# A change to a kernel

A Trainium2 kernel in raw Bass. Each change is traced through the code before it is run; then its result is given, and at the end why.

## The inputs

From the reference program:

~~~python
kernel_name = 'mk_gnn_preln_d4_gnn_r16_2e2a41'
~~~

The reference program's inputs, by name, type and shape:

~~~text
x: float32 [625, 768]
src: int32 [10000]
dst: int32 [10000]
edge_type_3: int32 [10000]
node_type_3: int32 [625]
L0_gnn_W1: float32 [768, 2048]
L0_gnn_a1_src: float32 [4, 512]
L0_gnn_a1_dst: float32 [4, 512]
L0_gnn_b1: float32 [2048]
L0_gnn_W2: float32 [2048, 768]
L0_gnn_a2_src: float32 [1, 768]
L0_gnn_a2_dst: float32 [1, 768]
L0_gnn_b2: float32 [768]
L1_gnn_W1: float32 [768, 2048]
L1_gnn_att_src1: float32 [4, 512]
L1_gnn_att_dst1: float32 [4, 512]
L1_gnn_b1: float32 [2048]
L1_gnn_W2: float32 [2048, 768]
L1_gnn_att_src2: float32 [1, 768]
L1_gnn_att_dst2: float32 [1, 768]
L1_gnn_b2: float32 [768]
L2_gnn_node_emb: float32 [3, 128]
L2_gnn_w_rel1: float32 [3, 896, 896]
L2_gnn_w_root1: float32 [896, 896]
L2_gnn_b1: float32 [896]
L2_gnn_w_rel2: float32 [3, 896, 768]
L2_gnn_w_root2: float32 [896, 768]
L2_gnn_b2: float32 [768]
L2_gnn_w_rel3: float32 [3, 768, 768]
L2_gnn_w_root3: float32 [768, 768]
L2_gnn_b3: float32 [768]
L3_gnn_W1: float32 [768, 768]
L3_gnn_a_src1: float32 [8, 96]
L3_gnn_a_dst1: float32 [8, 96]
L3_gnn_b1: float32 [768]
L3_gnn_W2: float32 [768, 768]
L3_gnn_a_src2: float32 [1, 768]
L3_gnn_a_dst2: float32 [1, 768]
L3_gnn_b2: float32 [768]
~~~

## The kernel

This version passes the check below. Parts that the changes do not touch are left out, as marked.

~~~python
import numpy as np
import concourse.bass as bass
from concourse import mybir
from contextlib import ExitStack
F32, F32R, F16, BF16 = mybir.dt.float32, mybir.dt.float32r, mybir.dt.float16, mybir.dt.bfloat16
U16, I32 = mybir.dt.uint16, mybir.dt.int32
ALU, ACT, AX = mybir.AluOpType, mybir.ActivationFunctionType, mybir.AxisListType
N, D, E, R, TD = 625, 768, 10000, 3, 128
NT = 5
P = N // NT
NP = 628
HC = NP // 2
ET = E // P
EG = 2
NG = ET // EG
SLOTS = 2 * EG
KW = 125
NW = R * N // KW
NB = 16
SP2 = N + 1
BANK = 512
BANKS = 8
STAGED, SPLIT = 3 * 384, 5 * 384
LOADS = 4
WMAX = 384
SLOPE, EPS, ABSENT, FLOOR = 0.2, 1e-5, -1e37, -1e30
PASSES = ((0, 0), (0, 1), (1, 0))
EARLY_K = 4
FIRST_MATRIX = {3: ("project", 3, 0, 384)}
EXACT = 4096.0
CLONES = 2
GAT_HEADS = {0: (4, 512), 1: (4, 512), 3: (8, 96)}
RGCN_IN = {1: 7, 2: 7, 3: 6}
RGCN_CHUNKS = {1: ((0, 384), (384, 256), (640, 256)), 2: ((0, 384), (384, 384)), 3: ((0, 384), (384, 384))}
SCRATCH = 512
class Signals:
    def __init__(self, sems, known):
        self.sems, self.known, self.counts, self.seen = sems, known, dict.fromkeys(sems, 0), {}
    def up(self, name, *key, by=1):
        self.counts[name] += by
        self.seen[key] = (name, self.counts[name])
        return self.sems[name], by
    def same(self, key, *other):
        self.seen[other] = self.seen[key]
    def at(self, *key):
        name, value = self.known.get(key, (next(iter(self.sems)), 1))
        return self.sems[name], value
def groups(w):
    return ((0, 4, 256), (4, 1, 256)) if w <= 256 else ((0, 2, BANK), (2, 2, BANK), (4, 1, BANK))
def tick(l, h, t, lag=3):
    if t == 0:
        yield ("mask_rows", l, h, 0)
    if 0 <= t < NT:
        yield ("score_rows", l, h, t)
    if t + 1 < NT:
        yield ("mask_rows", l, h, t + 1)
    if 1 <= t <= NT:
        yield ("softmax", l, h, t - 1)
    if lag <= t < NT + lag:
        yield ("attention_T", l, h, t - lag)
def rows_of(s):
    yield ("rows", s)
    yield ("rows_lo", s)
    yield ("dots", s)
def wide_heads(l):
    heads = 4
    def chunk(h, i):
        return ("project", l, 2 * h + i, 256)
    def scored(h, d):
        yield ("mask_rows", l, h, d)
        yield ("score_rows", l, h, d)
        if d:
            yield ("softmax", l, h, d - 1)
    if l == 0:
        tiles = [(h, i, k) for h, i in ((0, 0), (0, 1), (1, 0)) for k in range(6)]
        def k_tile():
            h, i, k = tiles.pop(0)
            yield ("part", chunk(h, i), k, k + 1)
            yield ("split", chunk(h, i), k + 1)
            if h == 0 and k == 5:
                yield ("rows", chunk(h, i))
# ... lines 82 to 180 left out
def gat_steps(l):
    heads, dh = GAT_HEADS[l]
    if l == 3:
        yield ("project", l, 0, 384)
        yield from rows_of(("project", l, 0, 384))
        yield ("part", ("project", l, 1, 384), 0, 2)
        yield from (("score_sum", l, 0), ("spread", l, 0), ("scores", l, 0), ("mask_rows", l, 0, 0))
        yield ("project", l, 1, 384)
        yield ("split", ("project", l, 1, 384), 1)
        for t in range(heads * NT + 3):
            h, d = t // NT, t % NT
            if h < heads:
                yield ("score_rows", l, h, d)
                if d == 1 and h + 1 < heads:
                    yield ("score_sum", l, h + 1)
                if d == NT - 1 and h + 1 < heads:
                    yield ("scores", l, h + 1)
            if t + 1 < heads * NT:
                yield ("mask_rows", l, (t + 1) // NT, (t + 1) % NT)
            if h > 1 and d == 2:
                yield ("elu_sum", l, h - 2, 0)
            if 0 < t <= heads * NT:
                yield ("softmax", l, (t - 1) // NT, (t - 1) % NT)
            if h > 1 and d == 2:
                yield ("elu_high", l, h - 2, 0)
            if t == 2:
                yield from rows_of(("project", l, 1, 384))
            if t >= 3:
                yield ("attention_T", l, (t - 3) // NT, (t - 3) % NT)
            if d == 2 and h + 1 < heads:
                yield ("spread", l, h + 1)
            if h and d == 4:
                yield ("aggregate", l, h - 1, 0)
            if h > 1 and d == 0:
                yield ("aggregate_rest", l, h - 2, 0)
            if h > 1 and d == 1:
                yield ("elu", l, h - 2, 0)
        h = heads - 1
        yield from (("aggregate", l, h, 0), ("aggregate_rest", l, h, 0), ("elu", l, h, 0), ("elu_sum", l, h, 0), ("elu_high", l, h, 0))
    else:
        yield from wide_heads(l)
    h = heads
    for c in range(3):
        yield ("project2", l, c, 256)
        yield from rows_of(("project2", l, c, 256))
    yield from (("score_sum", l, h), ("spread", l, h), ("scores", l, h))
    lag = 2 if l == 3 else 3
    for t in range(NT + lag):
        yield from tick(l, h, t, lag)
        if l == 1 and t == 5:
            yield ("split", ("relation", 1, 0, 0, 384), 0)
        if t >= 4:
            yield ("output", l, t - 4)
            if t > 4 and l != 3:
                yield ("norm_T", l + 1, t - 5)
    for d in range(NT + lag - 4, NT):
        yield ("output", l, d)
    if l != 3:
        yield ("norm_T", l + 1, NT - 2)
        yield ("norm_T", l + 1, NT - 1)
def rgcn_steps():
    yield ("embed",)
    for i in (1, 2, 3):
        for c, (f0, w) in enumerate(RGCN_CHUNKS[i]):
            for r in range(R):
                yield ("relation", i, c, r, w)
                yield ("rows", ("relation", i, c, r, w))
                yield ("rows_lo", ("relation", i, c, r, w))
                if i == 1 and c == 0:
                    if r == 0:
                        for k in range(R):
                            yield ("degrees", k)
                    for d in range(NT):
                        yield ("mean_T", r, d)
            if i < 3:
                for f in range(w // 128):
                    yield ("combine", i, c, f)
                    for r in range(R):
                        yield ("relation_sum", i, c, f, r)
            else:
                yield ("combine_rows", c)
                for d in range(NT):
                    yield ("combine_tile", c, d)
                    yield ("row_part", c, d)
                    if c and d:
                        yield ("norm_T", 3, d - 1)
    first = FIRST_MATRIX[3]
    yield ("early", first)
    yield ("norm_T", 3, NT - 1)
    yield ("late", first)
    yield ("split", first, 1)
def steps():
    yield ("split", ("project", 0, 0, 256), 0)
    yield ("touches",)
    for d in range(2):
        yield ("load_x", d)
    yield ("bounds",)
    for d in range(2, NT):
        yield ("load_x", d)
    for d in range(NT):
        yield ("norm_T", 0, d)
    yield from gat_steps(0)
    yield from gat_steps(1)
    yield from rgcn_steps()
    yield ("graph_again",)
    yield from gat_steps(3)
def weight_tiles(I):
    out, begun = {}, dict.fromkeys(FIRST_MATRIX.values(), EARLY_K)
    def begin(s, tiles):
        if s in FIRST_MATRIX.values():
            out["early", s] = tiles[:EARLY_K]
    for l, (heads, dh) in GAT_HEADS.items():
        w1, w2 = I[f"W1_{l}"], I[f"W2_{l}"]
        rows = 128 if l < 3 else 96
        for step in gat_steps(l):
            s, part = (step[1], step[2:]) if step[0] == "part" else (step, None)
            if s[0] == "project":
                c, w = s[2:]
                tiles = [(w1[128 * k:128 * k + 128, c * w:c * w + w], 128, w) for k in range(6)]
            if s[0] == "project2":
                c, w = s[2:]
                tiles = [(w2[rows * k:rows * k + rows, c * w:c * w + w], rows, w)
                         for k in range(heads * dh // rows)]
            if s[0] in ("project", "project2"):
                begin(s, tiles)
                k0, k1 = part or (begun.get(s, 0), len(tiles))
                out[step] = tiles[k0:k1]
                begun[s] = k1
    for s in rgcn_steps():
        if s[0] == "relation":
            _, i, c, r, w = s
            f0 = RGCN_CHUNKS[i][c][0]
            tiles = [(I[f"rel_{i}"][r, 128 * k:128 * k + 128, f0:f0 + w], 128, w) for k in range(RGCN_IN[i])]
            begin(s, tiles)
            out[s] = tiles[begun.get(s, 0):]
        if s[0] == "combine":
            _, i, c, f = s
            f0 = RGCN_CHUNKS[i][c][0] + 128 * f
            out[s] = [(I[f"root_{i}"][128 * k:128 * k + 128, f0:f0 + 128], 128, 128) for k in range(RGCN_IN[i])]
        if s[0] == "combine_rows":
            f0, w = RGCN_CHUNKS[3][s[1]]
            out[s] = [(I["root_3"][128 * k:128 * k + 128, f0:f0 + w], 128, w) for k in range(RGCN_IN[3])]
    return out, begun
def build(nc, I, out, known):
    ctx = ExitStack()
    with ctx:
        STEPS = list(steps())
# ... lines 328 to 338 left out
        def ring(columns):
            wide = next(first_tile[s] for s in STEPS if s[0] == "relation")
            at_col, before = [], []
            for n in range(len(W)):
                size = 256 if n < wide else WMAX
                i = (n if n < wide else n - wide) % (columns // size)
                at_col.append(i * size)
                over = [m for m in range(max(0, n - 16), n)
                        if at_col[m] < i * size + size and i * size < at_col[m] + (256 if m < wide else WMAX)]
                before.append(over[-1] if over else None)
            return at_col, before
        stage_col, stage_before = ring(STAGED)
        pair_col, pair_before = ring(SPLIT)
        def staged(n):
            _, rows, w = W[n]
            return stage[:rows, stage_col[n]:stage_col[n] + w]
        def pair(n, part, w=None):
            _, rows, width = W[n]
            return pairs[:rows, part, pair_col[n]:pair_col[n] + (w or width)]
# ... lines 358 to 387 left out
        sems = {n: ctx.enter_context(nc.semaphore(n)) for n in names + dmas}
        G = Signals(sems, known)
        up, at = G.up, G.at
        base = -(-nc.sbuf_base // 32) * 32
        def sb(name, shape, dt, off):
            off = -(-off // 32) * 32
            return nc.alloc_sbuf_tensor_at(name, shape, dt, offset=base + off)
        tile_b = 2 * NP * 4
        XB = sb("XB", [128, 7, 2, NP], F32R, 0)
        o1 = 7 * tile_b
        XA = sb("XA", [128, 9, 2, NP], F32R, o1)
        og = o1 + 9 * tile_b
        def sg(name, shape, dt, size):
            nonlocal og
            t = sb(name, shape, dt, og)
            og += -(-size // 32) * 32
            return t
        Hg = sg("Hg", [P, NT, 2, 1024], F32R, NT * 2 * 1024 * 4)
        AT = sg("AT", [P, NT, 2, NP], F32R, NT * 2 * NP * 4)
        oprob = og
        prob = sg("prob", [P, NT, NP], F32, NT * NP * 4)
        lnc = sg("lnc", [P, NT, NP], F32, NT * NP * 4)
        asb = sg("asb", [P, 2, NP], F32, 2 * NP * 4)
        ab = sg("ab", [P, 2, 2, WMAX], F32, 4 * WMAX * 4)
        mx = sg("mx", [P, NT], F32, 32)
        den = sg("den", [P, NT], F32, 32)
        rden = sg("rden", [P, NT], F32, 32)
        asp = sg("asp", [P, 2, 8, NT], F32, 2 * 8 * NT * 4)
        asq = sg("asq", [P, 2, NT], F32, 2 * NT * 4)
        ad8 = sg("ad8", [P, 2, NT], F32, 2 * NT * 4)
        asad = sg("asad", [P, 2, 2, NT], F32, 4 * NT * 4)
        b2b = sb("b2b", [P, D], F32, og)
        full = sg("full", [P, NT, 256], F32, NT * 1024)
        ojunk = og
        junk = sg("junk", [P, 2, WMAX], BF16, 4 * WMAX)
        cg_in = sb("cg_in", [P, NT, NP], U16, oprob)
        cw_again = sb("cw_again", [P, 2, NP], F32, oprob + NT * NP * 2)
        ol = o1 + 7 * tile_b
        MT = sb("MT", [128, R, NT, NP], F32R, ol); ol += R * NT * NP * 4
        Hl = sb("Hl", [128, NT, R, 2, WMAX], F32R, ol); ol += NT * R * 2 * WMAX * 4
        cr_in = sb("cr_in", [P, NT, R * N], U16, 0)
        mean = sb("mean", [P, NT, NP], F32, NT * R * N * 2)
        ol = oprob + 3 * tile_b + 2048
        def sl(name, shape, dt, size):
            nonlocal ol
            t = sb(name, shape, dt, ol)
            ol += -(-size // 32) * 32
            return t
        pick = sl("pick", [128, CLONES, NP], F32, CLONES * NP * 4)
        node32 = sl("node32", [128, NP], I32, NP * 4)
        degrees = sl("degrees", [128, R, NP], F32, R * NP * 4)
        scaled = sl("scaled", [128, 2, NP], F32, 2 * NP * 4)
# ... lines 440 to 442 left out
        def sc(name, shape, dt, size):
            nonlocal oc
            t = sb(name, shape, dt, oc)
            oc += -(-size // 32) * 32
            return t
        CW = R * N + 1
# ... lines 449 to 489 left out
        def sa(name, shape, dt, size):
            nonlocal oa
            t = sb(name, shape, dt, oa)
            oa += -(-size // 32) * 32
            return t
        stage = sa("stage", [128, STAGED], F32, STAGED * 4)
# ... lines 496 to 529 left out
        x_scr = nc.dram_tensor("x_scratch", [3, N, D], F32).ap()
        cr_scr = nc.dram_tensor("relation_counts", [N * R, N], U16).ap()
        deg_scr = nc.dram_tensor("relation_degrees", [N * R], F32).ap()
        cn_scr = nc.dram_tensor("edge_counts", [N, NP], U16).ap()
        ps = ctx.enter_context(nc.psum_tensor("ps", [128, BANKS * BANK], F32))
        fill_of, place, user = {}, [], {}
        def slot(q):
            s0 = place[q] * BANK
            return ps[:, s0:min(s0 + 2 * BANK, BANKS * BANK)]
        def halves(q, rows, n=HC):
            return slot(q).rearrange("p (c n) -> p c n", c=2)[:rows, :, :n]
        def pitched(q):
            return slot(q)[:P, :NT * 128].rearrange("p (j c) -> p j c", j=NT)[:, :, :P]
        def h2(ap):
            return ap.rearrange("p (c n) -> p c n", c=2)
        def source(s):
            if s[0] == "project":
                return [(XB, k, 128) for k in range(6)]
            if s[0] == "project2":
                if s[1] == 3:
                    return [(XA, k, 96) for k in range(8)]
                return [(XA, k, 128) if k < 9 else (XB, k - 9, 128) for k in range(16)]
            return [((XB if s[1] == 2 else XA), k, 128) for k in range(RGCN_IN[s[1]])]
        def source_ready(s, k):
            if s[0] == "project":
                return ("input lo", s[1], NT - 1)
            if s[0] == "project2":
                return ("x2 lo", s[1], k) if s[1] == 3 else ("x2 lo", s[1], k // 4, k % 4)
            if s[1] == 1:
                return ("embed lo",) if k == 6 else ("input lo", 2, NT - 1)
            c = next(c for c, (f0, w) in enumerate(RGCN_CHUNKS[s[1] - 1]) if f0 <= 128 * k < f0 + w)
            return ("stage lo", s[1] - 1, c, k - RGCN_CHUNKS[s[1] - 1][c][0] // 128)
        def row_dest(s, s0, n, part, w):
            if s[0] == "project":
                c0 = s[2] * w % 1024
                return Hg[:, s0:s0 + n, part, c0:c0 + w]
            if s[0] == "project2":
                return Hg[:, s0:s0 + n, part, s[2] * w:s[2] * w + w]
            return Hl[:rows_in(s, s0), s0:s0 + n, s[3], part, :w]
        def copied(s):
            return s[0] == "project" and s[-1] == 256
        def psum_rows(q, n, pitch, w, rows=P):
            return slot(q)[:rows, :n * pitch].rearrange("p (n c) -> p n c", n=n)[:, :, :w]
        def rows_in(s, t):
            return P + CLONES if s[0] == "relation" and t == NT - 1 else P
        def att_of(l, h):
            return XB if l == 3 and h % 2 else AT
        gat_projects = [s[1] for s in STEPS if s[0] == "rows" and s[1][0] in ("project", "project2")]
        narrow_projects = [s for s in gat_projects if s[0] == "project" and s[-1] == 256]
        def pieces(s):
            if s[0] == "project" and s[1] == 3:
                return [(4 * s[2] + i, 96 * i, 96) for i in range(4)]
            return [(s[2] if s[0] == "project2" else s[2] % 2, 0, s[3])]
        def last_piece(s):
            _, l, h = s
            heads = GAT_HEADS[l][0]
            if h == heads:
                return ("project2", l, 2, 256)
            return ("project", l, 2 * h + 1, 256) if l < 3 else ("project", l, h // 4, 384)
# ... lines 589 to 603 left out
        def agg_key(l, h, f):
            return (l, h, f) if l < 3 else (l, h)
        def x2_place(l, h, f):
            if l == 3:
                return XA, h
            i = 4 * h + f
            return (XA, i) if i < 9 else (XB, i - 9)
        block = ctx.enter_context(nc.Block())
        @block.tensor
        def _(pe):
# ... lines 614 to 631 left out
            for s in STEPS:
# ... lines 633 to 692 left out
                elif kind in ("attention_T", "mean_T"):
                    M = prob if kind == "attention_T" else mean
# ... lines 695 to 868 left out
                elif kind == "combine_tile":
# ... lines 870 to 876 left out
                        q = acquire("combine_tile", c, d, r, banks=1)
# ... lines 878 to 887 left out
        def _(sp):
            loaded, parted = [0], 0
            def load_weights(upto):
                while loaded[0] < min(upto, len(W)):
                    n = loaded[0]
                    ap = W[n][0]
                    if stage_before[n] is not None:
                        sp.wait_ge(*at("weights lo", stage_before[n]))
                    sp.dma_start(staged(n), ap).then_inc(
                        *up(f"weight_in{n % LOADS}", "weights in", n, by=16))
                    loaded[0] += 1
            sp.dma_start(gdst32[:, :], I["dst"]).then_inc(*up("edges_in", "targets in", by=16))
            sp.dma_start(edge32[:, :, :], I["edges"]).then_inc(*up("edges_in", "edges in", by=16))
            for s in STEPS:
                if s[0] == "count" and s[1] >= 0:
                    w = s[1]
                    sp.wait_ge(*at("relation counts", w))
                    sp.dma_start(cr_scr[KW * w:KW * w + KW, :], cr[:, w % 2, :N]).then_inc(
                        *up(f"counts_out{w % 2}", "counts out", w, by=16))
                    if w % 3 == 2:
                        d = w // 3
                        sp.wait_ge(*at("counts out", w))
                        sp.wait_ge(*at("counts out", w - 1))
                        sp.dma_start(cr_back[:, d, :].rearrange("p (r n) -> p r n", r=R),
                                     cr_scr[R * P * d:R * P * d + R * P, :].rearrange("(p r) n -> p r n", r=R)).then_inc(
# ... lines 913 to 920 left out
                if s[0] == "graph":
                    d = s[1]
                    sp.wait_ge(*at("edge counts", d))
                    sp.dma_start(cn_scr[P * d:P * d + P, :], cn[:, d % 2, :]).then_inc(
                        *up(f"graph_out{d % 2}", "graph out", d, by=16))
                parted = max(parted, split_limit(s))
                load_weights(next((n for n in range(len(W)) if stage_before[n] is not None and stage_before[n] >= parted),
                                  len(W)))
            for d in (NT - 2, NT - 1):
                sp.wait_ge(*at("graph out", d))
            for w in (NW - 2, NW - 1):
                sp.wait_ge(*at("counts out", w))
        @block.gpsimd
        def _(pool):
            split = [0]
            def split_lo(upto):
                while split[0] < min(upto, len(W)):
                    n = split[0]
                    pool.wait_ge(*at("weights hi", n))
                    nc.gpsimd.tensor_tensor(pair(n, 1), staged(n), pair(n, 0).bitcast(F32), ALU.subtract).then_inc(
                        *up("weights_lo", "weights lo", n))
                    split[0] += 1
# ... lines 943 to 954 left out
            def root(n):
# ... lines 956 to 968 left out
                nc.gpsimd.tensor_tensor(nb[:, b, :], nb[:, b, :], rstd[:, b, :], ALU.mult).then_inc(
                    *up("norm_scale", "norm shift", n))
            def log_mask(again, d, whole, b):
                pool.wait_ge(*at("log counts", again, d))
                nc.gpsimd.tensor_tensor(lnc[:, d, :N], lnc[:, d, :N], whole[:, b, :N], ALU.add).then_inc(
                    *up("log_mask", "mask", again, d))
            for s in STEPS:
# ... lines 976 to 985 left out
                    pool.wait_ge(*at("x in", i))
                    nc.gpsimd.tensor_tensor(xl[:, i % 2, :], xl[:, i % 2, :], b2b[:, :], ALU.add).then_inc(
                        *up("x_bias", "x and bias", i))
                elif kind == "graph":
                    d = s[1]
                    pool.wait_ge(*at("edge counts", d))
                    nc.gpsimd.tensor_scalar(lnc[:, d, :N], cn[:, d % 2, :N], 0.0, ABSENT, ALU.is_equal,
                                            ALU.mult).then_inc(*up("pool_step", "absent", False, d))
                    pool.wait_ge(*at("absent", False, d))
                    pool.wait_ge(*at("self loops", d))
                    nc.gpsimd.tensor_scalar(lnc[:, d, P * d:P * d + P], diag[:, d % 2, :], 0.0, ABSENT, ALU.is_equal,
                                            ALU.mult).then_inc(*up("pool_step", "absent self", d))
                    pool.wait_ge(*at("absent self", d))
                    log_mask(False, d, cw, 1 - d % 2)
                elif kind == "graph_again":
                    for d in range(NT):
                        log_mask(True, d, cw_again, d % 2)
                elif kind == "embed":
                    nc.gpsimd.iota(rii[:, :], pattern=[[0, 1]], base=0, channel_multiplier=1).then_inc(
                        *up("pool_step", "relation ids"))
                    nc.gpsimd.iota(node32[:, :], pattern=[[1, NP]], base=0, channel_multiplier=0).then_inc(
                        *up("pool_step", "node ids"))
                if s in norm_of:
                    root(norm_order[norm_of[s]])
        @block.scalar
        def _(act):
            A = nc.scalar.activation
            split = [0]
            def split_hi(upto):
                while split[0] < min(upto, len(W)):
                    n = split[0]
                    act.wait_ge(*at("weights in", n))
                    if pair_before[n] is not None:
                        act.wait_ge(*at("weights used", pair_before[n]))
                    A(pair(n, 0), staged(n), ACT.Copy).then_inc(
                        *up("weights_hi", "weights hi", n))
                    split[0] += 1
# ... lines 1023 to 1039 left out
            def load_vectors(i):
                s = gat_projects[i]
                if i >= 2:
                    act.wait_ge(*at("vectors read", i - 2))
                w = s[3]
                for v, name in enumerate(("a1", "a2")[s[0] == "project2"] + x for x in ("src", "dst")):
                    src = I[f"{name}_{s[1]}"][s[2] * w:s[2] * w + w]
                    act.dma_start(ab[:, i % 2, v, :w], src.partition_broadcast(P)).then_inc(
                        *up(f"att_vec{i % 2}", "vectors in", i, v, by=16))
            def store_x(i, ap, dst):
                act.dma_start(dst, ap).then_inc(*up(f"x_out{i % 2}", "x stored", i, by=16))
            def norm_rows(n, x_ap):
                b = n % 2
                act.wait_ge(*at("norm shift", n))
                l, d = norm_list[n]
                if l:
                    act.wait_ge(*at("filled", "norm_T", *norm_list[n - 1]))
                A(hn[:, :] if l else h_first[:, d], x_ap, ACT.Relu, bias=nb[:, b, :], scale=rstd[:, b, :]).then_inc(
                    *up("norm_rows", "norm rows", *norm_list[n]))
# ... lines 1059 to 1073 left out
            def log_self(d):
                b, wb = d % 2, 1 - d % 2
                act.wait_ge(*at("edge counts", d))
                if d >= 2:
                    act.wait_ge(*at("mask", False, d - 2))
                A(cw[:, wb, :N], cn[:, b, :N], ACT.Ln, bias=tiny[:, :]).then_inc(
                    *up("log_counts", "log edges", d))
                act.wait_ge(*at("self loops", d))
                act.wait_ge(*at("log edges", d))
                A(cw[:, wb, P * d:P * d + P], diag[:, b, :], ACT.Ln, bias=tiny[:, :]).then_inc(
                    *up("log_counts", "log counts", False, d))
            def log_counts(again, d, whole):
                act.wait_ge(*at("at least one", again, d))
                A(whole[:, d % 2, :N], whole[:, d % 2, :N], ACT.Ln).then_inc(
                    *up("log_counts", "log counts", again, d))
            def transposed_hi(s, dest, name):
                d = s[-1]
                act.wait_ge(*at("filled", *s))
                A(dest[:P, 0:NT, 0, P * d:P * d + P], pitched(fill_of[s]), ACT.Copy).then_inc(
                    *up("att_hi", name + " hi", *s[1:]))
            act.dma_start(b1t[:, :16], I["b1_0"]).then_inc(*up("bias_in", "b1 in", 0, by=16))
            for d in range(NT):
                act.dma_start(x_first[:, d], I["x"][P * d:P * d + P, :]).then_inc(
                    *up(f"x_first{d}", "x in", d, by=16))
            for s in STEPS:
# ... lines 1099 to 1106 left out
                elif kind == "count" and s[1] >= 0:
# ... lines 1108 to 1110 left out
                    if w >= 2:
                        act.wait_ge(*at("counts out", w - 2))
                    A(cr[:, w % 2, :].rearrange("p (c n) -> p c n", c=2), halves(q, P, SP2 // 2), ACT.Copy,
                      accum_out=deg[:, w:w + 1]).then_inc(*up("count_rows", "relation counts", w))
                    G.same(("relation counts", w), "free", q)
                elif kind == "graph":
                    log_self(s[1])
                elif kind == "norm_T":
                    l, d = s[1:]
                    X = XA if l == 2 else XB
# ... lines 1121 to 1162 left out
                elif kind == "attention_T":
# ... lines 1164 to 1173 left out
                    if (l, h, d) == (1, 4, NT - 1):
                        act.dma_start(nti[:, :], I["node_type"].partition_broadcast(R)).then_inc(
                            *up("small_in", "types in", by=16))
                        act.dma_start(emf[:, :], I["emb"]).then_inc(*up("small_in", "emb in", by=16))
                elif kind == "mean_T":
                    r, d = s[1:]
# ... lines 1180 to 1217 left out
                elif kind == "output":
                    l, d = s[1:]
                    i = xr[s]
                    if (l, d) == (1, 0):
                        act.wait_ge(*at("filled", "rows", ("project2", 1, 2, 256), 1))
                        act.wait_ge(*at("counts out", NW - 1))
                        act.wait_ge(*at("counts out", NW - 2))
                        act.dma_start(cr_in[:, :, :].rearrange("p t (r n) -> p t r n", r=R),
                                      cr_scr.rearrange("(t p r) n -> p t r n", p=P, r=R)).then_inc(
# ... lines 1227 to 1245 left out
                elif kind == "combine":
# ... lines 1247 to 1255 left out
                    else:
                        act.wait_ge(*at("stage lo", *combine_list[n - 2][1:]))
                    A(h2(rl[:, n % 2, :]), halves(q, 128), ACT.Identity, bias=b1t[:, bcol:bcol + 1]).then_inc(
                        *up("stage_root", "stage root", *s[1:]))
                    G.same(("stage root", *s[1:]), "free", q)
                elif kind == "relation_sum":
                    _, i, c, f, r = s
                    if r == R - 1:
                        act.wait_ge(*at("stage sum", i, c, f))
                        X, xi = (XB if i == 1 else XA), RGCN_CHUNKS[i][c][0] // 128 + f
                        n = combine_order["combine", i, c, f]
                        A(X[:, xi, 0, :], rl[:, n % 2, :], ACT.Relu).then_inc(*up("x2_hi", "stage hi", i, c, f))
                elif kind == "combine_rows":
                    if s[1] == 0:
                        act.wait_ge(*at("stage lo", 2, 1, 2))
                        act.dma_start(b3b[:, :], I["b3_3"].partition_broadcast(P)).then_inc(
                            *up("bias2_in", "b3 in", by=16))
                        load_x(xr["row_part", 0, 0])
                elif kind == "row_part":
                    c, d = s[1:]
                    i = xr[s]
                    if (c, d) != (1, NT - 1):
                        load_x(i + 1)
                    if c == 0:
                        act.wait_ge(*at("x added", i))
                        store_x(i, xo[:, i % 2, :384], x_scr[1, P * d:P * d + P, :384])
                    else:
                        norm_rows(norm_order[(3, d)], xo[:, i % 2, :])
                        store_x(i, xo[:, i % 2, :], x_scr[2, P * d:P * d + P, :])
                elif kind == "graph_again":
                    act.wait_ge(*at("filled", "combine_tile", 1, NT - 1, R - 1))
                    act.wait_ge(*at("graph out", NT - 2))
                    act.wait_ge(*at("graph out", NT - 1))
                    act.dma_start(cg_in[:, :, :], cn_scr.rearrange("(t p) n -> p t n", p=P)).then_inc(
                        *up("graph_in", "graph in", by=16))
                    act.dma_start(b1t[:96, :8], I["b1_3"]).then_inc(*up("bias_in", "b1 in", 3, by=16))
                    load_vectors(len(gat_projects) - 5)
                    for d in range(NT):
                        log_counts(True, d, cw_again)
            for b in range(2):
                act.wait_ge(*at("x stored", len(xr_keys) - 1 - b))
        @block.vector
        def _(dve):
            V = nc.vector
            last_tile = None
            junks, picks_done = [0], [0]
            def stats(n, x_ap):
                b = n % 2
                if n >= 2:
                    dve.wait_ge(*at("norm scale", n - 2))
                for i in range(2):
                    V.bn_stats(bns[:, b, i, :], x_ap[:, 384 * i:384 * i + 384]).then_inc(
                        *up("dve_step", "half stats", n, i))
                dve.wait_ge(*at("half stats", n, 1))
                V.bn_aggr(mv[:, b, :], bns[:, b, :, :].rearrange("p a c -> p (a c)")).then_inc(
                    *up("norm_stats", "norm stats", n))
            bound_steps = iter(range(50))
            def step(instruction):
                key = ("bounds step", next(bound_steps))
                instruction.then_inc(*up("bounds_step", *key))
                dve.wait_ge(*at(*key))
            def minus_hi(out_ap, whole, hi_ap):
                return V.tensor_tensor(out_ap, whole, hi_ap.bitcast(F32), ALU.subtract)
            def finish_tile():
                nonlocal last_tile
                if last_tile is not None:
                    X, xi, m, b, hi, lo = last_tile
                    dve.wait_ge(*at(*hi))
                    if lo[0] == "stage lo":
                        V.scalar_tensor_tensor(out=X[:, xi, 1, :], in0=rl[:, b, :], scalar=0.0,
                                               in1=X[:, xi, 0, :].bitcast(F32), op0=ALU.max,
                                               op1=ALU.subtract).then_inc(*up("x2_lo", *lo))
                    else:
                        minus_hi(X[:m, xi, 1, :], rl[:m, b, :], X[:m, xi, 0, :]).then_inc(*up("x2_lo", *lo))
                last_tile = None
            def transposed_lo(s, dest, name):
                d = s[-1]
                dve.wait_ge(*at(name + " hi", *s[1:]))
                c = slice(P * d, P * d + P)
                minus_hi(dest[:P, 0:NT, 1, c], pitched(fill_of[s]), dest[:P, 0:NT, 0, c]).then_inc(
                    *up("att_lo", name + " lo", *s[1:]))
                G.same((name + " lo", *s[1:]), "free", fill_of[s])
            def sum_relations(d):
                b = d % 2
                dve.wait_ge(*at("counts back", d))
                if d >= 2:
                    dve.wait_ge(*at("graph out", d - 2))
                    dve.wait_ge(*at("mask", False, d - 2))
                T = V.tensor_tensor
                T(cn[:, b, :N], cr_back[:, d, :N], cr_back[:, d, N:2 * N], ALU.add).then_inc(
                    *up("edge_sums", "two relations", d))
                dve.wait_ge(*at("two relations", d))
                T(cn[:, b, :N], cn[:, b, :N], cr_back[:, d, 2 * N:3 * N], ALU.add).then_inc(
                    *up("edge_sums", "edge counts", d))
                dve.wait_ge(*at("edge counts", d))
                dve.wait_ge(*at("ident"))
                T(diag[:, b, :], cn[:, b, P * d:P * d + P], ident[:P, :P], ALU.add).then_inc(
# ... lines 1353 to 1355 left out
            def pick_columns(out_of, rows, n):
                for j in range(CLONES):
                    k = picks_done[0]
                    picks_done[0] += 1
                    if k >= 2:
                        dve.wait_ge(*at("pick", k - 2))
                    V.tensor_tensor_reduce(out=picked[:n, k % 2, :N], in0=rows, in1=pick[:n, j, :N], scale=1.0,
                                           scalar=0.0, op0=ALU.mult, op1=ALU.add, accum_out=out_of(j)).then_inc(
                        *up("stage_step", "pick", k))
                return "pick", picks_done[0] - 1
            def count_columns(r):
                if r == 0:
                    V.memset(MT[:, :, :, N:NP].bitcast(F32), 0.0).then_inc(*up("mean_step", "MT pad"))
                    dve.wait_ge(*at("counts in"))
                for d in range(NT):
                    counts = cr_in[:, d, N * r:N * r + N]
# ... lines 1372 to 1375 left out
                dve.wait_ge(*at(*last))
                V.tensor_scalar(column[:, :, :], column[:, :, :], -EXACT, 0.0, ALU.add, ALU.max).then_inc(
                    *up("mean_step", "beyond", r))
                dve.wait_ge(*at("beyond", r))
                V.tensor_scalar(mean[:, :, N:N + 1], column[:, :, 0:1], EXACT, None, ALU.min).then_inc(
                    *up("mean_step", "first clone", r))
                dve.wait_ge(*at("first clone", r))
                V.scalar_tensor_tensor(out=mean[:, :, N + 1:N + 2], in0=mean[:, :, N:N + 1], scalar=once[:P, :],
                                       in1=column[:, :, 1:2], op0=ALU.mult, op1=ALU.add).then_inc(
                    *up("mean_step", "rows ready", "mean_T", r, 0))
                for d in range(1, NT):
                    G.same(("rows ready", "mean_T", r, 0), "rows ready", "mean_T", r, d)
            def score_pads(again):
                V.memset(asb[:, :, N:NP], 0.0).then_inc(*up("graph", "score pad", again))
                V.memset(lnc[:, :, N:NP], FLOOR).then_inc(*up("graph", "mask pad", again))
                dve.wait_ge(*at("mask pad", again))
            def mask_again():
                score_pads(True)
                for d in range(NT):
                    V.tensor_scalar(lnc[:, d, :N], cg_in[:, d, :N], 0.0, ABSENT, ALU.is_equal, ALU.mult).then_inc(
                        *up("graph", "absent", True, d))
                    if d >= 2:
                        dve.wait_ge(*at("mask", True, d - 2))
                    V.tensor_scalar(cw_again[:, d % 2, :N], cg_in[:, d, :N], 1.0, None, ALU.max).then_inc(
                        *up("graph", "at least one", True, d))
            V.memset(cn[:, :, N:NP], 0).then_inc(*up("graph", "cn pad"))
            V.memset(repeats[:, :, N:NP], 0.0)
            V.memset(tiny[:, :], -1.0 / FLOOR)
            V.memset(ones16[:, :], 1.0).then_inc(*up("repeats", "ones"))
            V.memset(AT[:, :, :, N:NP].bitcast(F32), 0.0).then_inc(*up("graph", "AT pad"))
            score_pads(False)
            for s in STEPS:
                kind = s[0]
                if kind not in ("mask_rows", "score_rows", "softmax", "attention_T", "aggregate", "elu", "elu_high", "combine", "relation_sum", "part",
                                "split", "early", "late", "spread") or (kind == "attention_T" and s[1] < 3):
                    finish_tile()
                if kind == "load_x":
                    i = xr[s]
                    dve.wait_ge(*at("x in", i))
                    stats(s[1], x_first[:, s[1]])
                elif kind == "norm_T":
                    l, d = s[1:]
                    X = XA if l == 2 else XB
# ... lines 1419 to 1536 left out
                    def note(instruction):
                        key = ("repeat", next(n))
                        instruction.then_inc(*up("repeat_step", *key))
                        dve.wait_ge(*at(*key))
# ... lines 1541 to 1709 left out
                elif kind == "embed":
# ... lines 1711 to 1714 left out
                    for j in range(CLONES):
                        V.tensor_scalar(pick[:, j, :], scaled[:, 0, :], pick_id[:, j:j + 1], None,
                                        ALU.is_equal).then_inc(*up("embed", "pick rows", j))
                    dve.wait_ge(*at("emb in"))
                    V.tensor_copy(ntf[:, :], nti[:, :]).then_inc(*up("embed", "types float"))
                    V.memset(nth[:, N:NP].bitcast(F32), 0.0).then_inc(*up("embed", "types pad"))
                    dve.wait_ge(*at("relation ids"))
                    V.tensor_copy(rid[:, :], rii[:, :]).then_inc(*up("embed", "ids float"))
                    V.tensor_copy(emh[:, 0, :], emf[:, :]).then_inc(*up("embed", "emb hi"))
                    dve.wait_ge(*at("emb hi"))
                    minus_hi(emh[:, 1, :], emf[:, :], emh[:, 0, :])
                    V.tensor_scalar(nth[:, :N], ntf[:, :], rid[:, :], None, ALU.is_equal).then_inc(
                        *up("embed", "types"))
                    dve.wait_ge(*at("types"))
# ... lines 1729 to 1739 left out
                elif kind == "relation_sum":
# ... lines 1741 to 1751 left out
                    if r == 0:
                        dve.wait_ge(*at("stage root", i, c, f))
                    else:
                        dve.wait_ge(*at("added", m - 1))
# ... lines 1756 to 1764 left out
                elif kind == "row_part":
# ... lines 1766 to 1782 left out
                    for r in range(R):
                        qr = fill_of["combine_tile", c, d, r]
                        dve.wait_ge(*at("part sum", c, d, r - 1))
                        dve.wait_ge(*at("filled", "combine_tile", c, d, r))
                        V.scalar_tensor_tensor(out=xh, in0=slot(qr)[:P, :384], scalar=inv[:, d, r:r + 1], in1=xh,
                                               op0=ALU.mult, op1=ALU.add).then_inc(
                            *up("dve_step", "part sum", c, d, r))
                        G.same(("part sum", c, d, r), "free", qr)
                    dve.wait_ge(*at("part sum", c, d, R - 1))
                    dve.wait_ge(*at("x in", i))
                    last = V.scalar_tensor_tensor(out=xh, in0=xh, scalar=0.0, in1=xl[:, i % 2, c0:c0 + 384],
                                                  op0=ALU.max, op1=ALU.add)
                    if c:
                        last = V.tensor_copy(xo[:, i % 2, :384], xl[:, i % 2, :384])
                    last.then_inc(*up("x_added", "x added", i))
                    G.same(("x added", i), "x read", i)
                    if c:
                        dve.wait_ge(*at("x added", i))
                        n = norm_order[(3, d)]
                        stats(n, xo[:, i % 2, :])
                elif kind == "graph_again":
                    dve.wait_ge(*at("filled", "combine_tile", 1, NT - 1, R - 1))
                    V.memset(AT[:, :, :, N:NP].bitcast(F32), 0.0).then_inc(*up("graph", "AT pad again"))
                    V.memset(XB[:, 0:6, :, N:NP].bitcast(F32), 0.0).then_inc(*up("graph", "XB pad"))
                    dve.wait_ge(*at("graph in"))
                    mask_again()
    return G.seen
def describe(nc, inputs):
    arrays = {}
    for name, a in inputs.items():
        arrays[name] = nc.dram_tensor(f"in_{name}", a.shape, mybir.dt.from_np(a.dtype), kind="ExternalInput").ap()
    return arrays, nc.dram_tensor("out_x", (N, D), F32, kind="ExternalOutput").ap()
def laid_out(k):
    c = np.ascontiguousarray
    edges = np.stack([k["src"], k["dst"], k["edge_type_3"]]).reshape(3, ET, P)
    out = {"x": c(k["x"]), "edges": c(edges.transpose(2, 0, 1)), "dst": c(k["dst"].reshape(NG, EG * P)),
           "node_type": c(k["node_type_3"]),
           "emb": c(k["L2_gnn_node_emb"])}
    names = {0: ("a1_src", "a1_dst", "a2_src", "a2_dst"), 1: ("att_src1", "att_dst1", "att_src2", "att_dst2"),
             3: ("a_src1", "a_dst1", "a_src2", "a_dst2")}
    for l, (s1, d1, s2, d2) in names.items():
        g = f"L{l}_gnn_"
        rows = 128 if l < 3 else 96
# ... lines 1826 to 1835 left out
def kernel(**inputs):
    import concourse.bacc as bacc
    from concourse.bass_utils import run_bass_kernel_spmd
    arrays = laid_out({n: np.asarray(a) for n, a in inputs.items()})
    known = {}
    for _ in range(2):
        nc = bacc.Bacc("TRN2", target_bir_lowering=False, num_devices=1, dynamic_dma_scratch_size=SCRATCH)
        I, out = describe(nc, arrays)
        known = build(nc, I, out, known)
    r = run_bass_kernel_spmd(nc, [{f"in_{n}": a for n, a in arrays.items()}], core_ids=[0])
    return r.results[0]["out_x"]
~~~

## The check

Each version is built for the chip and then run in the instruction-level simulator with its race detector on. The run must end, and the outputs must be finite and agree with the reference within bounds. A version can fail by a data race, a semaphore race, a deadlock, NaN or inf, wrong values, a read of memory that it has not written, or a refusal by the build. The simulator fills memory that was never written with NaN and refuses most reads of bytes that still belong to an earlier tile.

## Change 1, to the kernel above

~~~diff
--- before.py
+++ after.py
@@ -32,6 +32,7 @@
 GAT_HEADS = {0: (4, 512), 1: (4, 512), 3: (8, 96)}
 RGCN_IN = {1: 7, 2: 7, 3: 6}
 RGCN_CHUNKS = {1: ((0, 384), (384, 256), (640, 256)), 2: ((0, 384), (384, 384)), 3: ((0, 384), (384, 384))}
+AGAIN_AFTER = {(0, 1): (0, 1), (0, 2): (2, 3), (1, 0): (4,)}
 SCRATCH = 512
 class Signals:
     def __init__(self, sems, known):
@@ -246,6 +247,11 @@
                 yield ("relation", i, c, r, w)
                 yield ("rows", ("relation", i, c, r, w))
                 yield ("rows_lo", ("relation", i, c, r, w))
+                if i == 3:
+                    if (c, r) == (0, 0):
+                        yield ("graph_load",)
+                    for d in AGAIN_AFTER.get((c, r), ()):
+                        yield ("graph_again", d)
                 if i == 1 and c == 0:
                     if r == 0:
                         for k in range(R):
@@ -282,7 +288,7 @@
     yield from gat_steps(0)
     yield from gat_steps(1)
     yield from rgcn_steps()
-    yield ("graph_again",)
+    yield ("pads_again",)
     yield from gat_steps(3)
 def weight_tiles(I):
     out, begun = {}, dict.fromkeys(FIRST_MATRIX.values(), EARLY_K)
@@ -420,8 +426,9 @@
         full = sg("full", [P, NT, 256], F32, NT * 1024)
         ojunk = og
         junk = sg("junk", [P, 2, WMAX], BF16, 4 * WMAX)
-        cg_in = sb("cg_in", [P, NT, NP], U16, oprob)
-        cw_again = sb("cw_again", [P, 2, NP], F32, oprob + NT * NP * 2)
+        cg_four = sb("cg_four", [P, NT - 1, NP], U16, o1 + 6 * tile_b)
+        cg_last = sb("cg_last", [P, NP], U16, 6 * tile_b + 4 * D)
+        cw_again = sb("cw_again", [P, 2, NP], F32, oprob + 2 * NT * NP * 4)
         ol = o1 + 7 * tile_b
         MT = sb("MT", [128, R, NT, NP], F32R, ol); ol += R * NT * NP * 4
         Hl = sb("Hl", [128, NT, R, 2, WMAX], F32R, ol); ol += NT * R * 2 * WMAX * 4
@@ -998,8 +1005,8 @@
                     pool.wait_ge(*at("absent self", d))
                     log_mask(False, d, cw, 1 - d % 2)
                 elif kind == "graph_again":
-                    for d in range(NT):
-                        log_mask(True, d, cw_again, d % 2)
+                    d = s[1]
+                    log_mask(True, d, cw_again, d % 2)
                 elif kind == "embed":
                     nc.gpsimd.iota(rii[:, :], pattern=[[0, 1]], base=0, channel_multiplier=1).then_inc(
                         *up("pool_step", "relation ids"))
@@ -1282,16 +1289,19 @@
                     else:
                         norm_rows(norm_order[(3, d)], xo[:, i % 2, :])
                         store_x(i, xo[:, i % 2, :], x_scr[2, P * d:P * d + P, :])
-                elif kind == "graph_again":
-                    act.wait_ge(*at("filled", "combine_tile", 1, NT - 1, R - 1))
+                elif kind == "graph_load":
+                    act.wait_ge(*at("filled", "rows", ("relation", 3, 0, 0, 384), 0))
+                    act.wait_ge(*at("stage lo", 2, 1, 2))
                     act.wait_ge(*at("graph out", NT - 2))
                     act.wait_ge(*at("graph out", NT - 1))
-                    act.dma_start(cg_in[:, :, :], cn_scr.rearrange("(t p) n -> p t n", p=P)).then_inc(
+                    act.dma_start(cg_four[:, :, :], cn_scr[:P * (NT - 1), :].rearrange("(t p) n -> p t n", p=P)).then_inc(
+                        *up("graph_in", "four in", by=16))
+                    act.dma_start(cg_last[:, :], cn_scr[P * (NT - 1):, :]).then_inc(
                         *up("graph_in", "graph in", by=16))
                     act.dma_start(b1t[:96, :8], I["b1_3"]).then_inc(*up("bias_in", "b1 in", 3, by=16))
                     load_vectors(len(gat_projects) - 5)
-                    for d in range(NT):
-                        log_counts(True, d, cw_again)
+                elif kind == "graph_again":
+                    log_counts(True, s[1], cw_again)
             for b in range(2):
                 act.wait_ge(*at("x stored", len(xr_keys) - 1 - b))
         @block.vector
@@ -1389,15 +1399,18 @@
                 V.memset(asb[:, :, N:NP], 0.0).then_inc(*up("graph", "score pad", again))
                 V.memset(lnc[:, :, N:NP], FLOOR).then_inc(*up("graph", "mask pad", again))
                 dve.wait_ge(*at("mask pad", again))
-            def mask_again():
-                score_pads(True)
-                for d in range(NT):
-                    V.tensor_scalar(lnc[:, d, :N], cg_in[:, d, :N], 0.0, ABSENT, ALU.is_equal, ALU.mult).then_inc(
-                        *up("graph", "absent", True, d))
-                    if d >= 2:
-                        dve.wait_ge(*at("mask", True, d - 2))
-                    V.tensor_scalar(cw_again[:, d % 2, :N], cg_in[:, d, :N], 1.0, None, ALU.max).then_inc(
-                        *up("graph", "at least one", True, d))
+            def mask_again(d):
+                if d == 0:
+                    dve.wait_ge(*at("stage lo", 2, 1, 2))
+                    score_pads(True)
+                    dve.wait_ge(*at("graph in"))
+                counts = cg_four[:, d, :N] if d < NT - 1 else cg_last[:, :N]
+                V.tensor_scalar(lnc[:, d, :N], counts, 0.0, ABSENT, ALU.is_equal, ALU.mult).then_inc(
+                    *up("graph", "absent", True, d))
+                if d >= 2:
+                    dve.wait_ge(*at("mask", True, d - 2))
+                V.tensor_scalar(cw_again[:, d % 2, :N], counts, 1.0, None, ALU.max).then_inc(
+                    *up("graph", "at least one", True, d))
             V.memset(cn[:, :, N:NP], 0).then_inc(*up("graph", "cn pad"))
             V.memset(repeats[:, :, N:NP], 0.0)
             V.memset(tiny[:, :], -1.0 / FLOOR)
@@ -1801,11 +1814,11 @@
                         n = norm_order[(3, d)]
                         stats(n, xo[:, i % 2, :])
                 elif kind == "graph_again":
+                    mask_again(s[1])
+                elif kind == "pads_again":
                     dve.wait_ge(*at("filled", "combine_tile", 1, NT - 1, R - 1))
                     V.memset(AT[:, :, :, N:NP].bitcast(F32), 0.0).then_inc(*up("graph", "AT pad again"))
                     V.memset(XB[:, 0:6, :, N:NP].bitcast(F32), 0.0).then_inc(*up("graph", "XB pad"))
-                    dve.wait_ge(*at("graph in"))
-                    mask_again()
     return G.seen
 def describe(nc, inputs):
     arrays = {}
~~~

### Trace

**Step 1. The hunks.**
- `AGAIN_AFTER`: new step placement, tiles 0,1 after relation (3,0,1), tiles 2,3 after (3,0,2), tile 4 after (3,1,0).
- `rgcn_steps`: yields `("graph_load",)` after (3,0,0), and `("graph_again", d)`.
- `steps`: `graph_again` becomes `pads_again`.
- Buffers: `cg_in` splits into `cg_four` and `cg_last`; `cw_again` moves to `oprob + 2 * NT * NP * 4`.
- GpSimd: one `log_mask(True, d, ...)` per step.
- ScalarE: `graph_load` issues two DMAs on `graph_in`, b1 on `bias_in`, and the vectors; `graph_again` does one `log_counts`.
- VectorE: `mask_again(d)`, with pads at d = 0; `pads_again` keeps two memsets.

**Step 2. Addresses, relative to `base`.**
`tile_b` = 2·628·4 = 5024. XB is 0..35168, XA 35168..80384, Hg 80384..121344, AT 121344..146464, so `oprob` = 146464. `prob` is 12560 bytes, and `sg` rounds its advance to 12576. Thus `lnc` starts at 159040 and ends at 171600; `asb` is 171616..176640 and `ab` 176640..182784. MT is 70336..108016 and Hl 108032..154112. `pick` starts at 146464+15072+2048 = 163584, `node32` at 168608, `degrees` at 171136..178672, `scaled` after it.

**Step 3. The count buffers.**
`cg_four` is at 35168+30144 = 65312 and takes 4·628·2 = 5024 bytes, to 70336. That is XA tile 6 exactly, ending where MT begins. Stage 3 reads XA tiles 0..5 and stage 2 wrote only 0..5; tile 6 was stage 1 input. `cg_last` is 33216..34472, inside XB tile 6, a stage 2 input. Can PE still be reading it? ScalarE waits for `"filled", "rows", ("relation", 3, 0, 0, 384), 0`, and PE matmuls complete in program order, so stage 2 reads are over. Norm for layer 3 goes to XB tiles 0..5. These homes hold.

**Step 4. The loads.**
Both copies raise `graph_in`, by 32 in total. Only "graph in" is waited on, the second value, so all 32 must arrive. The Trainium skill's DMA page warns about intermediate counts on a shared semaphore; "four in" has no waiter, so no intermediate count is used. The source range `cn_scr` is fenced by the two "graph out" waits.

**Step 5. Vectors and bias.**
`load_vectors` writes `ab` over `degrees` and `scaled`. The wait on "stage lo" 2,1,2 follows the last stage 2 sum, which closes the printed uses. `b1t` is last read by stage 2's `stage root`, which that same wait covers. `bias_in` now carries b1 in 3 and then b3 in, perhaps both in flight. The b3 wait needs the full sum. The b1 in 3 waiter is in left-out lines, so this part stays open.

**Step 6. Early pad writes.**
`score_pads(True)` writes pads of `asb` and `lnc` over `degrees`, `node32` and `pick`. VectorE first waits on "stage lo" 2,1,2. `finish_tile` raises that at a preceding `relation` step, since that kind is not in its exclusion list. It does not wait on itself for ever.

**Step 7. Where `cw_again` really starts.**
146464 + 2·5·628·4 = 171584, already a multiple of 32. Is it clear of `lnc`? No: `lnc` ends at 171600, because the formula omits the 16 bytes of rounding after `prob`. The overlap is 171584..171600. Within `lnc` that is byte 12544, element 3136 = 4·628+624, so `lnc[:, 4, 624:628]` shares bytes with `cw_again[:, 0, 0:4]`. Column 624 is a real column, since N = 625; the other three are pads.
Row 1 of `cw_again` starts at 174096, so elements 5..7 cover `asb[:, 0, 625:628]` at 174116. The pad memset there is ordered earlier, as "mask pad" is a later count on the same semaphore and is waited on. The zeros are lost, though.

**Step 8. The trips.**
- d=0: pads written and waited on. Absent goes to `lnc[:,0]`, then `cw_again[:,0,:625]` overwrites the FLOOR pads of `lnc` tile 4.
- d=1: row 1, away from `lnc`.
- d=2: row 0 again, after "mask" True 0; absent goes to `lnc[:,2]`, disjoint.
- d=3: row 1, after "mask" True 1.
- d=4: `V.tensor_scalar(lnc[:, d, :N], counts, ...)` writes `lnc[:,4,624]`. Then `dve.wait_ge(*at("mask", True, d - 2))` waits for tile 2's GpSimd result. Then `V.tensor_scalar(cw_again[:, d % 2, :N], counts, ...)` writes `cw_again[:,0,0]`, the same four bytes.

**Step 9. Is the d=4 pair ordered?**
The first write raises `graph` as "absent", True, 4, and VectorE does not wait on it before the second. The intervening wait names mask 2, raised before either write depends on it. Issue order remains. The Trainium skill's VectorE page says that the drain between operations is not a data-visibility fence, measured for read-after-write; it does not state a write-after-write rule. The kernel itself orders such pairs explicitly: `act.wait_ge(*at("log edges", d))` stands between two overlapping writes of `cw`, and `pool.wait_ge(*at("absent", False, d))` between two of `lnc`. Here no line does so: two writes to the same bytes are unordered.

**Step 10. Other engines on those bytes.**
Does absent 4 also race with tile 2's Ln and add on `cw_again[:,0,0]`? VectorE has directly waited only through mask 1. Between them lie combine_rows and relation (3,1,0), whose row copies and weight splits probably order ScalarE and GpSimd before it; `row_hi` and `split_limit` are partly left out, so this is unresolved. After the second write, "at least one" and "log counts" order the Ln and the add.

**Step 11. The values, if execution continues.**
At d=4 `lnc[:,4,624]` holds ln(max(count of column 0, 1)), then adds the log for column 624. The ABSENT value −1e37 is lost, so up to 125 rows gain a false connection, and pads 625..627 hold logs instead of FLOOR. These are finite, so wrong attention would follow in layer 3.

**Step 12. The rest.**
`pads_again` keeps its wait on the last `combine_tile`. Mask completion still precedes layer 3 use through the "mask" keys. Operands stay U16 or fp32 in SBUF, legal for their engines.

**Step 13. Weighing.**
The misplacement of `cw_again` by 16 bytes is certain. It yields an unordered double write on VectorE at tile 4 during stage 3, before any output can be compared, and wrong values behind it. The forecast is a data race first; wrong values rank second should same-engine overlapping writes be accepted as ordered.

Verdict before the run: it fails with a data race (chance of passing: 3 in 100).

### Result

The version failed with a data race.

~~~text
RaceCondition: Single-core race (core 0)
WRITE(cw_again_69) without proper synchronization with prior op WRITE(lnc_54) which is DVE instruction #1592, but this WRITE is only synchronized with DVE instructions through #1588.
Prior Instruction I-20919 : DVE TensorScalarPtr out=[dt.float32@lnc_54_set+2512:[[3140, 125], [1, 625]]] in=[dt.uint16@cg_last_68_set:[[628, 125], [1, 625]], 0, -10000000000000000000000000000000000000] op0=AluOpType.is_equal reverse0=False op1=AluOpType.mult reverse1=False apply_transpose=False is_tensor_scalar_addr=False is_scalar_tensor_tensor=False is_tensor_tensor_scan=False negate_second_output=False  update:S[graph]++1
Current Instruction I-20921 : DVE TensorScalarPtr wait:S[log_mask]>=8 out=[dt.float32@cw_again_69_set:[[1256, 125], [1, 625]]] in=[dt.uint16@cg_last_68_set:[[628, 125], [1, 625]], 1] op0=AluOpType.max reverse0=False op1=AluOpType.bypass reverse1=False apply_transpose=False is_tensor_scalar_addr=False is_scalar_tensor_tensor=False is_tensor_tensor_scan=False negate_second_output=False  update:S[graph]++1
~~~

## Trying a fix

Steps 7 and 9 found it: prior I-20919 writes `lnc` at +2512, tile 4; I-20921 writes `cw_again`, and its `log_mask` wait reaches only DVE #1588, before #1592. The repair must count `sg`'s padding for `prob` and `lnc`, placing `cw_again` exactly on `asb`, 171616.

~~~diff
--- before.py
+++ after.py
@@ -429,5 +429,5 @@
         cg_four = sb("cg_four", [P, NT - 1, NP], U16, o1 + 6 * tile_b)
         cg_last = sb("cg_last", [P, NP], U16, 6 * tile_b + 4 * D)
-        cw_again = sb("cw_again", [P, 2, NP], F32, oprob + 2 * NT * NP * 4)
+        cw_again = sb("cw_again", [P, 2, NP], F32, oprob + 2 * -(-NT * NP * 4 // 32) * 32)
         ol = o1 + 7 * tile_b
         MT = sb("MT", [128, R, NT, NP], F32R, ol); ol += R * NT * NP * 4
~~~

The offset becomes 146464 + 2·12576 = 171616, past the end of `lnc` at 171600, and 5024 bytes end at 176640, where `ab` begins. Rows now coincide with those of `asb`, and writes stop at column 624, so its zeroed pads survive. The remaining risk is a layer 3 write of `asb` in left-out lines before GpSimd finishes mask 4; the weight splits that follow likely order it. Chance of passing: 88 in 100.

The patched version passed the check.

The race detector reported nothing in this schedule once `cw_again` starts behind `lnc`; the patched version was not run on a chip. The patch cures the fault by separating the bytes, adds no wait and gives up no part of the change. `cw_again` now shares all its bytes with `asb`. That layer 3 writes `asb` after mask 4 was a guess at left-out lines, though the run raised no complaint there. The message does not credit the `log_mask` wait with #1588, as the try does: between tile 2's "at least one" and I-20919 the printed code has at least 22 VectorE instructions, two for tile 3 and four in each of five `row_part` steps, so that wait does not explain #1588.

## Why change 1 failed

The deciding rule comes from the message: two overlapping DVE writes need synchronization even on one queue. The Trainium skill's VectorE page measures a same-engine hazard for read-after-write. Before the change `cw_again` lay inside `prob` and ended at 157792, clear of `lnc` at 159040.

A chip would be harmed in any order of the two writes, by the code's arithmetic (not run): "absent" and the count cannot both survive.

The trace in hindsight. Step 7 found the 16-byte overlap and step 9 found the unordered pair, the one the message names. The addresses of `lnc`, `asb` and `cw_again`, the element 3136 = 4·628+624 and the `asb` offset 174116 recount correctly.

Step 5 is false where it says that `bias_in` carries both "b1 in" 3 and "b3 in": the printed line for b3 is `*up("bias2_in", "b3 in", by=16)`, a different semaphore. Its doubt about b1 and b3 in flight on one semaphore therefore falls away.

Step 10 rested on left-out lines. The report stops at I-20921 rather than at I-20919, which suggests that the earlier write was accepted as ordered in that schedule.

Step 11's wrong values were not seen in a run, because the race ended it first. By the code, the patched version lacks their cause and keeps the `asb` zeros of step 7.

To carry over. When a scratch buffer is moved to a hand-computed offset behind neighbours whose allocator rounds sizes up, recompute its start with that rounding and compare it with the neighbour's last byte. Then check the waits between writes to any shared bytes, even on one engine.
